# A change to a kernel

A Trainium2 kernel in Tile. Each change is traced through the code before it is run; then its result is given, and at the end why.

## The inputs

From the reference program:

~~~python
kernel_name = 'mk_adj_resnorm_d2_adj_64_948a06'
~~~

The reference program's inputs, by name, type and shape:

~~~text
x: float32 [128, 128, 64]
adj: float32 [128, 128, 128]
L0_gnn_W1: float32 [128, 192]
L0_gnn_b1: float32 [192]
L0_gnn_W2: float32 [192, 64]
L0_gnn_b2: float32 [64]
L1_gnn_W1: float32 [64, 64]
L1_gnn_b1: float32 [64]
L1_gnn_W2: float32 [64, 64]
L1_gnn_b2: float32 [64]
L1_gnn_W_ih: float32 [192, 64]
L1_gnn_b_ih: float32 [192]
L1_gnn_W_hh: float32 [192, 64]
L1_gnn_b_hh: float32 [192]
~~~

## The kernel

This version passes the check below. Parts that the changes do not touch are left out, as marked.

~~~python
from contextlib import ExitStack
import concourse.bass as bass
import concourse.tile as tile
from concourse import mybir
from concourse.masks import make_identity, make_upper_triangular
from concourse._compat import with_exitstack
F32 = mybir.dt.float32
BF16 = mybir.dt.bfloat16
I32 = mybir.dt.int32
AF = mybir.ActivationFunctionType
ALU = mybir.AluOpType
AX = mybir.AxisListType
N = 128
F = 64
H = 192
HC = 96
G = 4
K = 64
W0 = 8
W1 = 4
C = 2
CH = 2
BIGR = 2.0 ** 23
EPS = 1e-5
PER = 100000
TIMETABLE = {
    "load": (-314315,), "masks": (-311269,), "ranks": (-281416, -279535), "degrees": (-308187, -306446),
    "turned": (-216977, -18671), "counts": (-281475,), "offsets": (-278362, -266464, -265598, -235959, -228391),
    "owners": (-114645, -103252), "places": (-216789, -211240),
    "pieces": (-273038, -256927, -256090, -255753, -254760, -253942, -253284, -252972, -247923, -246753, -246417),
    "others": (-48642, -38879), "values0": (-204357, -202299, -202101), "pick0": (-247137, -218030, -194494, -155013),
    "pick1": (-206068, -139567), "over0": (-120619, -120619), "over2": (-131924, -127127), "base0": (-101199,),
    "base1": (-102633,), "base2": (-96559,), "base3": (-101881,), "together0": (-134369, -125773, -76972),
    "sums0": (-73878, -56171, -50536), "joined0": (-65395,), "joined2": (-53183,),
    "together1": (-94218, -93539, -86531), "together2": (-94335, -73037, -68500), "sums2": (-55924, -50305, -47321),
    "together3": (-61616, -60030, -56147), "second": (-42274, -40624, -38722, -25150, -24368, -16967),
    "turn": (-16540, -16540), "message1": (-10666, -8304), "message2": (-6900, -6900), "message3": (-968, 987),
    "gates": (8385, 8385, 8385, 9129, 11738, 16452),
    "update": (29284, 59775, 77080, 90142, 95754, 98858, 188885, 191998, 237400),
    "seed0": (-180512, -155698, -150193, -133964, -129794, -125285, -102887, -97382),
    "gather0": (-179308, -160035, -154379, -146286, -146286, -140618, -129197, -117272, -117053, -111617, -111617,
        -105650, -102042, -100325, -90953, -79402), "keep0": (-169743, -141798, -116680, -101316),
    "reduce": (-153421, -149190, -144739, -137648, -129147, -115457, -108253, -106534, -104490, -97870, -83890,
        -79398), "seed1": (-110899, -97109),
    "gather1": (-110262, -105807, -103429, -100737, -91128, -81296, -75692, -69470), "keep1": (-107690, -84784),
    "reduce1": (-105273, -102912, -99738, -80132, -70830, -63420),
}
SETUP = (-333823, -264135, -222944, -213662, -154103, -8690)
FIRST = {
    "load": (-271395, -221883), "masks": (-232310,), "ranks": (-209286, -196168), "degrees": (-223048, -223048),
    "turned": (-146650, -97829), "counts": (-190683,), "offsets": (-167728, -154503, -154503, -148847, -143308),
    "places": (-127603, -127603),
    "pieces": (-219515, -208038, -199294, -194740, -192183, -189935, -189798, -189169, -188701, -181475, -175675),
    "values0": (-189241, -187451, -179983), "pick0": (-187474, -178440, -165813, -152460),
    "pick1": (-116502, -108854), "over0": (-113117, -111941),
}
@with_exitstack
def adj_resnorm_kernel(
    ctx: ExitStack,
    tc: tile.TileContext,
    x: bass.AP,
    xT: bass.AP,
    adjT: bass.AP,
    w1: bass.AP,
    b1: bass.AP,
# ... lines 66 to 76 left out
):
    nc = tc.nc
    NB = x.shape[1]
    ng = NB // G
    const = ctx.enter_context(tc.tile_pool(name="const", bufs=1))
    ident = const.tile([N, N], F32, name="ident")
    ident_h = const.tile([N, N], BF16, name="ident_h")
    minus = const.tile([N, N], BF16, name="minus")
    upper = const.tile([N, N], F32, name="upper")
    incl = const.tile([N, N], BF16, name="incl")
    incl2 = const.tile([N, N], BF16, name="incl2")
    strict = const.tile([N, N], BF16, name="strict")
    strict_w = const.tile([N, N], BF16, name="strict_w")
    halves = const.tile([N, 2], BF16, name="halves")
    ones_h = const.tile([N, N], BF16, name="ones_h")
    zeros = const.tile([N, 512], BF16, name="zeros")
    nhalf = const.tile([N, G], F32, name="nhalf")
    nseg_all = const.tile([N, NB], BF16, name="nseg_all")
    iota = const.tile([N, N], BF16, name="iota")
    step = const.tile([N, N], BF16, name="step")
    ramp = const.tile([N, W0 + W1, N], BF16, name="ramp")
    wab = const.tile([N, 2, H], F32, name="wab")
    wall = const.tile([N, 2 * H], F32, name="wall")
    w2c = const.tile([N, 2, F], F32, name="w2c")
    b1c = const.tile([N, 2], F32, name="b1c")
    b2bc = const.tile([N, F], F32, name="b2bc")
    NBI = H + 256 + F
    bias = const.tile([N, NBI], F32, name="bias")
    three = const.tile([N, NBI], BF16, name="three")
    bi = const.tile([N, H], F32, name="bi")
    b1r, bias3, gb2 = three[:, 0:H], three[:, H : H + 256], three[:, H + 256 : NBI]
    gw1 = const.tile([N, N], F32, name="gw1")
    gw2 = const.tile([N, N], F32, name="gw2")
    gb1 = const.tile([N, 1], F32, name="gb1")
    wm = const.tile([N, H], F32, name="wm")
    wx = const.tile([N, H], F32, name="wx")
    def each(t, n):
        return t.rearrange("p (o c) -> p o c", o=1).to_broadcast([t.shape[0], n, t.shape[1]])
    def three_rows(cs, piece, at):
        for c in range(3):
            nc.vector.tensor_copy(piece[:, cs], bias[:, cs])
            if c == 0:
                nc.vector.tensor_scalar(three[:, cs], piece[:, cs], at[:, c : c + 1], None, ALU.mult)
            else:
                nc.vector.scalar_tensor_tensor(
                    out=three[:, cs], in0=piece[:, cs], scalar=at[:, c : c + 1], in1=three[:, cs],
                    op0=ALU.mult, op1=ALU.add,
                )
            if c < 2:
                nc.vector.tensor_sub(bias[:, cs], bias[:, cs], piece[:, cs])
    def setup(ps_g, ps_w):
        def spread(t, src):
            nc.sync.dma_start(t, src.rearrange("(o n) -> o n", o=1).to_broadcast(list(t.shape)))
# ... lines 130 to 160 left out
        at = const.tile([N, 3], F32, name="at")
        nc.vector.tensor_add(at, ident[:, 0:3], ident[:, F : F + 3])
        nc.vector.memset(gw1, 0.0)
        nc.vector.memset(gw2, 0.0)
        for i in range(3):
            p = ps_g.tile([N, 2, 512], F32, tag="g", name="pv")
            for c in range(2):
                nc.tensor.matmul(p[:, c, :], ones_h, zeros, start=True, stop=True)
        ips = ps_w.tile([N, N], F32, tag="w", name="ips")
        nc.tensor.matmul(ips, ones_h, strict, start=True, stop=True)
        yield
        nc.vector.tensor_add(wall[0:F, 0:H], wab[0:F, 0, :], wab[0:F, 1, :])
# ... lines 173 to 179 left out
        piece = const.tile([N, NBI], BF16, name="piece")
        three_rows(slice(0, H), piece, at)
        yield
        for t, src in ((gw1, g_w1), (gw2, g_w2)):
            for h in range(2):
                nc.sync.dma_start(t[h * F : (h + 1) * F, h * F : (h + 1) * F], src)
        spread(bi, b_ih)
        spread(bias[:, H + F : H + 256], b_hh)
        spread(bias[:, H + 256 : NBI], g_b2)
        spread(b2bc, b2)
        for h in range(2):
            hs = slice(h * F, (h + 1) * F)
            nc.sync.dma_start(gb1[hs], g_b1.rearrange("(h o) -> h o", o=1))
            nc.sync.dma_start(wm[hs, 0:F], w_ihT[:, 128:H])
            nc.sync.dma_start(wm[hs, F:H], w_ihT[:, 0:128])
            nc.sync.dma_start(wx[hs, :], w_hhT)
        yield
        nc.vector.tensor_copy(bias[:, H : H + F], bi[:, 128:H])
# ... lines 198 to 200 left out
    def wide(t, n, w=F):
        return t.rearrange("p (g o) -> p g o", o=1).to_broadcast([N, n, w])
    def made(s, key, pool, shape, dtype, **how):
        if key not in s:
            s[key] = pool.tile(shape, dtype, **how)
        return s[key]
    def tail_parts(s, work, ps_w, n, store):
        name = s["name"]
        side = nc.vector if name == str(ng - 1) else nc.gpsimd
        def layernorm(y, tag, into):
            stats = work.tile([N, n, 6], F32, tag="st" + tag, name=f"stats{tag}_{name}")
            mv = work.tile([N, n, 2], F32, tag="mv" + tag, name=f"mv{tag}_{name}")
            for i in range(n):
                nc.vector.bn_stats(stats[:, i, :], y[:, i, :])
            for i in range(n):
                nc.vector.bn_aggr(mv[:, i, :], stats[:, i, :])
            yield
            ve = work.tile([N, n], F32, tag="ve" + tag, name=f"ve{tag}_{name}")
            nc.gpsimd.tensor_scalar(ve, mv[:, :, 1], EPS, None, ALU.add)
            nm = work.tile([N, n], F32, tag="nm" + tag, name=f"nm{tag}_{name}")
            nc.gpsimd.tensor_scalar(nm, mv[:, :, 0], -1.0, None, ALU.mult)
            rs = work.tile([N, n], F32, tag="rs" + tag, name=f"rs{tag}_{name}")
            nc.gpsimd.tensor_tensor(rs, ve, nhalf[:, 0:n], ALU.pow)
            yield
            nc.gpsimd.tensor_tensor(nm, nm, rs, ALU.mult)
            yield
            s[into] = work.tile([N, n, F], F32, tag=into, name=f"{into}_{name}")
            for i in range(n):
                nc.scalar.activation(
                    s[into][:, i, :], y[:, i, :], AF.Identity, bias=nm[:, i : i + 1], scale=rs[:, i : i + 1]
                )
        def filler(n):
            if name == str(ng - 1):
                p = s["spare"]
                for i in range(n):
                    nc.tensor.matmul(p, ones_h, zeros, start=True, stop=True)
        def second():
            ps = [ps_w.tile([N, 2, F], F32, tag="w", name=f"pw{name}") for h in range(2)]
            hm = s["hmT"]
            for i in range(n):
                nc.tensor.matmul(ps[i % 2][:, i // 2, :], hm[:, i // 2, i % 2, :], w2c[:, 0, :], start=i < 2, stop=False)
            yield
            for i in range(n):
                hs = slice(i % 2 * F, (i % 2 + 1) * F)
                nc.tensor.matmul(ps[i % 2][:, i // 2, :], hm[hs, i // 2, 2, :], w2c[hs, 1, :], start=False, stop=i >= 2)
            yield
            y = work.tile([N, n, F], F32, tag="y0", name=f"y0_{name}")
            for h in range(2):
                nc.vector.tensor_add(y[:, h:n:2, :], ps[h], s["t4"][:, h:n:2, :])
            filler(9)
            yield from layernorm(y, "0", "x1")
        def turn():
            p = ps_w.tile([N, 2, N], F32, tag="w", name=f"pt{name}")
            for i in range(2):
                nc.tensor.transpose(p[:, i, :], s["x1"][:, 2 * i : 2 * i + 2, :], ident)
            yield
            filler(2)
            s["x1T"] = work.tile([N, 2, N], F32, tag="x1T", name=f"x1T{name}")
            nc.scalar.copy(s["x1T"], p)
        def message1():
            p = ps_w.tile([N, 2, N], F32, tag="w", name=f"pm{name}")
            nc.tensor.matmul(p, gw1, s["x1T"], start=True, stop=True)
            yield
            filler(2)
            s["m1"] = work.tile([N, 2, N], F32, tag="m1", name=f"m1_{name}")
            nc.scalar.activation(s["m1"], p, AF.Relu, bias=gb1)
        def message2():
            p = ps_w.tile([N, n, F], F32, tag="w", name=f"pn{name}")
            nc.tensor.matmul(p, ones_h, each(gb2, n), start=True, stop=False)
            for i in range(2):
                nc.tensor.matmul(p[:, 2 * i : 2 * i + 2, :], s["m1"][:, i, :], gw2, start=False, stop=i == 1)
            yield
            filler(1)
            s["m2"] = work.tile([N, n, F], F32, tag="m2", name=f"m2_{name}")
            nc.scalar.activation(s["m2"], p, AF.Relu)
        def message3():
            p = ps_w.tile([N, 2, N], F32, tag="w", name=f"pa{name}")
            for i in range(2):
                for h in range(2):
                    nc.tensor.matmul(
                        p[h * F : (h + 1) * F, i, :], s["m2"][:, 2 * i + h, :], s["adjT"][:, 2 * i + h, :],
                        start=True, stop=True,
                    )
            yield
            filler(1)
            s["mT"] = work.tile([N, 2, N], F32, tag="mT", name=f"mT{name}")
            nc.scalar.activation(s["mT"], p, AF.Relu)
        def gates():
            ps = [ps_w.tile([N, 2, 256], F32, tag="w", name=f"pg{name}") for h in range(2)]
            hs = [slice(h * F, (h + 1) * F) for h in range(2)]
            for h in range(2):
                nc.tensor.matmul(ps[h], ones_h[hs[h]], each(bias3[hs[h]], 2), start=True, stop=False)
            for i in range(2):
                for h in range(2):
                    nc.tensor.matmul(ps[h][:, i, F:256], s["x1T"][hs[h], i, :], wx[hs[h]], start=False, stop=False)
                for h in range(2):
                    nc.tensor.matmul(ps[h][:, i, 0:H], s["mT"][hs[h], i, :], wm[hs[h]], start=False, stop=i == 1)
                yield
            s["rz"] = work.tile([N, n, 128], F32, tag="rz", name=f"rz{name}")
            s["n"] = work.tile([N, n, F], F32, tag="n", name=f"n_{name}")
            t = work.tile([N, n, F], F32, tag="rh", name=f"rh{name}")
            for h in range(2):
                gs = slice(h, n, 2)
                nc.scalar.activation(s["rz"][:, gs], ps[h][:, :, F:H], AF.Sigmoid)
                yield
                nc.vector.tensor_mul(t[:, gs], s["rz"][:, gs, 0:F], ps[h][:, :, H:256])
                nc.vector.tensor_add(s["n"][:, gs], ps[h][:, :, 0:F], t[:, gs])
                yield
        def update():
            t = work.tile([N, n, F], F32, tag="tn", name=f"tn{name}")
            nc.scalar.activation(t, s["n"], AF.Tanh)
            yield
            a = work.tile([N, n, F], F32, tag="ua", name=f"ua{name}")
            side.tensor_tensor(a, s["x1"], t, ALU.subtract)
            yield
            b = work.tile([N, n, F], F32, tag="ub", name=f"ub{name}")
            side.tensor_tensor(b, a, s["rz"][:, :, F:128], ALU.mult)
            yield
            c = work.tile([N, n, F], F32, tag="uc", name=f"uc{name}")
            side.tensor_tensor(c, b, t, ALU.add)
            yield
            y = work.tile([N, n, F], F32, tag="y1", name=f"y1_{name}")
            side.tensor_tensor(y, c, s["x1"], ALU.add)
            yield
            yield from layernorm(y, "1", "o")
            store(s["o"])
        parts = {"second": second, "turn": turn, "message1": message1, "message2": message2, "message3": message3}
        parts["gates"] = gates
        parts["update"] = update
        return parts
    with ExitStack() as fast:
        loads = fast.enter_context(tc.tile_pool(name="loads", bufs=4))
        prep = fast.enter_context(tc.tile_pool(name="prep", bufs=2))
        main = fast.enter_context(tc.tile_pool(name="main", bufs=4))
        work = fast.enter_context(tc.tile_pool(name="work", bufs=2))
        ps_g = fast.enter_context(tc.tile_pool(name="ps_g", bufs=3, space=bass.MemoryType.PSUM))
        ps_w = fast.enter_context(tc.tile_pool(name="ps_w", bufs=2, space=bass.MemoryType.PSUM))
        def loading(s):
            def part():
                g = s["g"]
                gs = slice(g * G, (g + 1) * G)
                s["adjT"] = loads.tile([N, G, N], F32, tag="adjT", name=f"adjT{g}")
                nc.sync.dma_start(s["adjT"], adjT[:, gs, :])
                if g == 0:
                    yield
                s["xT"] = loads.tile([N, 2, N], F32, tag="xT", name=f"xT{g}")
                for h in range(2):
                    nc.sync.dma_start(s["xT"][h * F : (h + 1) * F], xT[:, g * G + h : (g + 1) * G : 2, :])
                s["x"] = loads.tile([N, G, F], F32, tag="x", name=f"x{g}")
                nc.sync.dma_start(s["x"], x[:, gs, :])
                yield
            return part
        def prep_parts(s):
            g = s["g"]
            def masks():
                s["maskT"] = prep.tile([N, G, N], BF16, tag="maskT", name=f"maskT{g}", bufs=3)
                nc.gpsimd.tensor_scalar(s["maskT"], s["adjT"], 0.0, None, ALU.is_gt)
                yield
            def ranks():
                p = ps_w.tile([N, G, N], F32, tag="w", name=f"pc{g}")
                nc.tensor.matmul(p, incl2, s["maskT"], start=True, stop=True)
                yield
                s["rankT"] = prep.tile([N, G, N], BF16, tag="rankT", name=f"rankT{g}")
                nc.scalar.copy(s["rankT"], p)
            def degrees():
                p = ps_w.tile([N, G, 2], F32, tag="w", name=f"pd{g}")
                for i in range(G):
                    nc.tensor.matmul(p[:, i, :], s["maskT"][:, i, :], halves, start=True, stop=True)
                yield
                s["deg"] = prep.tile([N, G], F32, tag="deg", name=f"deg{g}", bufs=3)
                nc.vector.tensor_reduce(s["deg"], p, AX.X, ALU.add)
                s["larger"] = prep.tile([N, G], F32, tag="larger", name=f"larger{g}")
                nc.vector.tensor_reduce(s["larger"], p, AX.X, ALU.max)
            def counts():
                up = prep.tile([N, G], F32, tag="up", name=f"up{g}")
                less = (W1 - 1) / (2.0 * W1)
                nc.gpsimd.tensor_scalar(up, s["larger"], 1.0 / W1, less - float(W0) / W1, ALU.mult, ALU.add)
                rnd = prep.tile([N, G], F32, tag="rnd", name=f"rnd{g}")
# ... lines 379 to 381 left out
                tot = prep.tile([N, G], F32, tag="tot", name=f"tot{g}")
                nc.gpsimd.tensor_scalar(tot, s["nseg"], 2.0 * W1, 2.0 * W0, ALU.mult, ALU.add)
                s["npad"] = prep.tile([N, G], F32, tag="npad", name=f"npad{g}")
                nc.gpsimd.tensor_tensor(s["npad"], tot, s["deg"], ALU.subtract)
                yield
            def offsets():
                p = ps_w.tile([N, 2, G], F32, tag="w", name=f"po{g}")
                for c, m in enumerate((strict, incl)):
                    nc.tensor.matmul(p[:, c, :], m, s["nseg"], start=True, stop=True)
                yield
                s["woff"] = prep.tile([N, G], BF16, tag="woff", name=f"woff{g}")
                nc.scalar.mul(s["woff"], p[:, 0, :], 2.0 * W1)
                yield
                s["till"] = prep.tile([N, G, N], BF16, tag="till", name=f"till{g}")
                nc.vector.tensor_tensor(s["till"], each(iota, G), wide(p[:, 1, :], G, N), ALU.is_lt)
                yield
                p = s["po"] = ps_w.tile([N, G, N], F32, tag="w", name=f"pp{g}")
                nc.tensor.matmul(p, step, s["till"], start=True, stop=True)
                yield
                s["own"] = prep.tile([N, G, N], BF16, tag="own", name=f"own{g}")
                nc.scalar.copy(s["own"], s["po"])
                s["own32"] = prep.tile([N, G, N], F32, tag="own32", name=f"own32_{g}")
                nc.scalar.copy(s["own32"], s["po"])
            def others():
                s["t4"] = prep.tile([N, G, F], F32, tag="t4", name=f"t4_{g}", bufs=3)
                nc.gpsimd.tensor_tensor(s["t4"], each(b2bc, G), wide(s["deg"], G), ALU.mult)
                yield
                nc.gpsimd.tensor_tensor(s["t4"], s["t4"], s["x"], ALU.add)
            def turned():
                s["rank"] = prep.tile([N, G, N], BF16, tag="rank", name=f"rank{g}")
                nc.sync.dma_start_transpose(s["rank"], s["rankT"].rearrange("p g n -> p (g n)"))
                yield
            def owners():
                t = prep.tile([N, G, N], BF16, tag="ownTh", name=f"ownTh{g}", bufs=1)
                nc.sync.dma_start_transpose(t, s["own"].rearrange("p g n -> p (g n)"))
                yield
                s["ownT"] = prep.tile([N, G, N], F32, tag="ownT", name=f"ownT{g}")
                nc.scalar.copy(s["ownT"], t)
            def places():
                p = ps_w.tile([N, G, N], F32, tag="w", name=f"ps{g}")
# ... lines 422 to 430 left out
                s["place"] = prep.tile([N, G, N], BF16, tag="place", name=f"place{g}")
                nc.scalar.copy(s["place"], p)
            def equal(name, rows, src, first):
                n = rows.stop - rows.start
                nc.vector.tensor_tensor(
                    s[name][:, rows],
                    s[src].rearrange("p (o g) n -> p o g n", o=1).to_broadcast([N, n, G, N]),
                    ramp[:, first : first + n].rearrange("p (n o) r -> p n o r", o=1).to_broadcast([N, n, G, N]),
                    ALU.is_equal,
                )
            def pick0():
                s["pick0"] = prep.tile([N, W0, G, N], BF16, tag="pick0", name=f"pick0_{g}")
                for a in range(0, W0, 2 * C):
                    equal("pick0", slice(a, a + 2 * C), "rankT", a)
                    yield
                v = s["pick0"].rearrange("p (q h c) g n -> p q h c g n", q=2, h=2)
                for q in range(2):
                    nc.vector.tensor_tensor(v[:, q, 1], v[:, q, 1], v[:, q, 0], ALU.subtract)
                    yield
            def pick1():
                s["pick1"] = prep.tile([N, 2 * W1 - 1, G, N], BF16, tag="pick1", name=f"pick1_{g}")
                equal("pick1", slice(0, W1), "place", W0)
                yield
                p = s["pick1"]
                nc.vector.tensor_tensor(p[:, W1:], p[:, 1:W1], p[:, 0 : W1 - 1], ALU.subtract)
                yield
            def projected(ps, cols):
                for i in range(2):
                    for h in range(2):
                        ks = slice(h * F, (h + 1) * F)
                        nc.tensor.matmul(
                            ps[h][:, i, :], s["xT"][ks, i, :], wall[ks, cols], start=i == 0, stop=False,
                            skip_group_check=True,
                        )
            def values():
                ps = [ps_w.tile([N, 2, H], F32, tag="w", name=f"pu{g}") for h in range(2)]
                projected(ps, slice(0, H))
                for h in range(2):
                    ks = slice(h * F, (h + 1) * F)
                    nc.tensor.matmul(ps[h], ones_h[ks], each(b1r[ks], 2), start=False, stop=True, skip_group_check=True)
                yield
                for h in range(2):
                    u = made(s, "u", prep, [N, G, H], F32, tag="u", name=f"u{g}")
                    nc.scalar.copy(u[:, h::2, :], ps[h])
                    yield
            def pieces():
                p = ps_g.tile([N, 2, 512], F32, tag="g", name="pv")
                ps = [view(p)[:, h] for h in range(2)]
                projected(ps, slice(H, 2 * H))
                yield
                b = [prep.tile([N, G, H], BF16, tag=f"b{c}", name=f"b{c}_{g}") for c in range(3)]
                s["b0"], s["b1"], s["b2"] = b
                for c in range(3):
                    for h in range(2):
                        nc.scalar.copy(b[c][:, h::2, :], ps[h])
                        yield
                    for h in range(2 if c < 2 else 0):
                        nc.tensor.matmul(
                            ps[h], minus, b[c][:, h::2, :], start=False, stop=c == 1, skip_group_check=True
                        )
                        yield
            return {
                "masks": masks, "ranks": ranks, "degrees": degrees, "counts": counts, "offsets": offsets,
                "turned": turned, "owners": owners, "places": places, "pieces": pieces, "others": others,
                "pick0": pick0, "pick1": pick1, "values0": values,
            }
        nu = (W0 // C, W1)
        order = [(i, k) for i in range(G) for k in range(nu[0])], [(q, k) for q in range(G // 2) for k in range(nu[1])]
        def view(p):
            return p[:, :, 0 : C * H].rearrange("p c (b h) -> p c b h", b=C)
        def seeds(s, t):
            def part():
                for i, k in order[t]:
                    if k % (CH, W1)[t]:
                        continue
                    p = s["pv", t, i, k // CH if t == 0 else 0] = ps_g.tile([N, 2, 512], F32, tag="g", name="pv")
                    v = view(p)
                    if t:
                        src = s["us", i].rearrange("p (c b) h -> p c b h", c=1)
                    else:
                        src = s["u"][:, i, :].rearrange("p (c b h) -> p c b h", c=1, b=1)
                    nc.scalar.copy(v, src.to_broadcast(list(v.shape)))
                    yield
            return part
        def over(s, i0):
            def part():
                g = s["g"]
                p = ps_w.tile([N, 2, H], F32, tag="w", name=f"pz{g}")
                for i in range(2):
                    nc.tensor.matmul(
                        p[:, i, :], s["own32"][:, i0 + i, :], s["u"][:, i0 + i, :], start=True, stop=True
                    )
                yield
                us = main.tile([N, 2, H], F32, tag="us", name=f"us{g}")
                s["us", i0 // 2] = us
                nc.scalar.copy(us, p)
            return part
        def gathers(s, t):
            def part():
                for i, k in order[t]:
                    v = view(s["pv", t, i, k // CH if t == 0 else 0])
                    for j in range(C):
                        pick, gr = (s["pick1"][:, k and W1 - 1 + k, 2 * i + j, :], 2 * i + j) if t else (s["pick0"][:, C * k + j, i, :], i)
                        for c in range(3):
                            for h in range(2):
                                ks = slice(h * K, (h + 1) * K)
                                nc.tensor.matmul(
                                    v[:, h, j, :], pick[ks], s[f"b{c}"][ks, gr, :],
                                    start=False, stop=c == 2, skip_group_check=True,
                                )
                    yield
            return part
        def kept(s, t, i):
            if t:
                return s["acc1", i]
            return s["acc0", i // 2][:, i % 2]
        def keeps(s, t):
            def part():
                for i in range((G, G // 2)[t]):
                    if t:
                        s["acc1", i] = main.tile([N, 2, C, H], F32, tag="acc1", name=f"acc1_{s['g']}")
                    else:
                        made(s, ("acc0", i // 2), main, [N, 2, 2, C, H], F32, tag="acc0", name=f"acc0_{s['g']}")
                    nc.scalar.activation(kept(s, t, i), view(s["pv", t, i, 0]), AF.Relu)
                    yield
            return part
        def adds(s, t):
            def part():
                for i, k in order[t]:
                    if k:
                        a = kept(s, t, i)
                        nc.vector.scalar_tensor_tensor(
                            out=a, in0=view(s["pv", t, i, k // CH if t == 0 else 0]), scalar=0.0, in1=a,
                            op0=ALU.max, op1=ALU.add,
                        )
                        yield
            return part
        def base(s, i):
            def part():
                nb = s["nb", i] = main.tile([N, H], F32, tag="nb", name=f"nb{s['g']}")
                nc.scalar.activation(nb, s["u"][:, i, :], AF.Relu, scale=s["npad"][:, i : i + 1])
                yield
            return part
        def together(s, i):
            def part():
                f = kept(s, 0, i)
                nc.gpsimd.tensor_tensor(f[:, 0], f[:, 0], f[:, 1], ALU.add)
                yield
                nc.gpsimd.tensor_tensor(f[:, 0, 0], f[:, 0, 0], f[:, 0, 1], ALU.add)
                yield
                fs = made(s, ("fs", i // 2), main, [N, 2, H], F32, tag="fs", name=f"fs{s['g']}")
                nc.gpsimd.tensor_tensor(fs[:, i % 2], f[:, 0, 0], s["nb", i], ALU.subtract)
                yield
            return part
        def joined(s, q):
            def part():
                f = kept(s, 1, q)
                nc.gpsimd.tensor_tensor(f[:, 0], f[:, 0], f[:, 1], ALU.add)
                yield
            return part
        def sums(s, i0):
            def part():
                g, q = s["g"], i0 // 2
                p = ps_w.tile([N, 3, N], F32, tag="w", name=f"ph{g}")
                fs = s["fs", q].rearrange("p b h -> p (b h)")
                for i, c in ((0, 0), (1, 2), (2, 1)):
                    nc.tensor.matmul(
                        p[:, i, :], fs[:, c * N : (c + 1) * N], ident, start=i == 0, stop=False, is_transpose=True,
                        skip_group_check=True,
                    )
                yield
                a = kept(s, 1, q)
                for i in range(2):
                    nc.tensor.matmul(
                        p[:, i, :], a[:, 0, i, i * F : i * F + N], s["ownT"][:, i0 + i, :], start=False, stop=True,
                        skip_group_check=True,
                    )
                for i in range(2):
                    nc.tensor.matmul(
                        p[i * F : (i + 1) * F, 2, :], a[:, 0, i, (1 - i) * N : (1 - i) * N + F], s["ownT"][:, i0 + i, :],
                        start=False, stop=True, skip_group_check=True,
                    )
                yield
                hmT = made(s, "hmT", main, [N, 2, 3, N], F32, tag="hmT", name=f"hmT{g}", bufs=2)
                nc.scalar.copy(hmT[:, q], p)
            return part
        def spare(s):
            def part():
                s["spare"] = ps_g.tile([N, 2, 512], F32, tag="g", name="spare")[:, 0, :]
                yield
            return part
        states = [{"g": g, "name": str(g)} for g in range(ng)]
        def storer(g):
            return lambda o: nc.sync.dma_start(out[:, g * G : (g + 1) * G, :], o)
        plan = {}
        name, g, run = "setup", -1, setup(ps_g, ps_w)
        for t in SETUP:
            plan.setdefault(t, []).append(run)
        for g in range(ng):
            s = states[g]
            parts = {"load": loading(s), **prep_parts(s), **tail_parts(s, work, ps_w, G, storer(g))}
            for t in range(2):
                parts.update({f"seed{t}": seeds(s, t), f"gather{t}": gathers(s, t), f"keep{t}": keeps(s, t)})
                parts["reduce" if t == 0 else "reduce1"] = adds(s, t)
            if g == ng - 1:
                parts["spare"] = spare(s)
            for i in range(G):
                parts.update({f"base{i}": base(s, i), f"together{i}": together(s, i)})
            for i in (0, 2):
                parts.update({f"over{i}": over(s, i), f"sums{i}": sums(s, i), f"joined{i}": joined(s, i // 2)})
            if g == ng - 1:
                plan.setdefault(g * PER + TIMETABLE["reduce"][-1] + 1, []).append(parts["spare"]())
            for name, times in TIMETABLE.items():
                if g == 0 and name in FIRST:
                    times = FIRST[name] + times[len(FIRST[name]) :]
                run = parts[name]()
                for t in times:
                    plan.setdefault(g * PER + t, []).append(run)
        with tc.manual_schedule():
            for t in sorted(plan):
                for run in plan[t]:
                    next(run, None)
    with ExitStack() as slow:
        one = slow.enter_context(tc.tile_pool(name="one", bufs=1))
        ps_o = slow.enter_context(tc.tile_pool(name="ps_o", bufs=1, space=bass.MemoryType.PSUM))
        ps_t = slow.enter_context(tc.tile_pool(name="ps_t", bufs=2, space=bass.MemoryType.PSUM))
        pt = ps_o.tile([1, NB], F32, name="pt")
        nc.tensor.matmul(pt, ones_h[:, 0:1], nseg_all, start=True, stop=True)
        most = one.tile([1, 1], F32, name="most")
        nc.vector.tensor_reduce(most, pt, AX.X, ALU.max)
        most_i = one.tile([1, 1], I32, name="most_i")
        nc.vector.tensor_copy(most_i, most)
        flag = nc.values_load(most_i, min_val=0, max_val=N * N)
        with tc.If(flag > N):
            with tc.For_i(0, NB, 1) as b:
                bs = bass.ds(b, 1)
                s = {"name": "d", "adjT": one.tile([N, G, N], F32, name="d_adjT")}
                hmT = s["hmT"] = one.tile([N, 2, 3, N], F32, name="d_hmT")
                s["t4"] = one.tile([N, G, F], F32, name="d_t4")
                for t in (s["adjT"], hmT, s["t4"]):
                    nc.vector.memset(t, 0.0)
                nc.sync.dma_start(s["adjT"][:, 0:1], adjT[:, bs, :])
                s["x"] = one.tile([N, 1, F], F32, name="d_x")
                nc.sync.dma_start(s["x"], x[:, bs, :])
                dxT = one.tile([F, 1, N], F32, name="d_xT")
                nc.sync.dma_start(dxT, xT[:, bs, :])
                maskT = one.tile([N, N], BF16, name="d_maskT")
                nc.vector.tensor_scalar(maskT, s["adjT"][:, 0, :], 0.0, None, ALU.is_gt)
                pm = ps_o.tile([N, N], BF16, tag="m", name="d_pm")
                nc.tensor.transpose(pm, maskT, ident_h)
                mask = one.tile([N, N], BF16, name="d_mask")
                nc.vector.tensor_copy(mask, pm)
                deg = one.tile([N, 1], F32, name="d_deg")
                nc.vector.tensor_reduce(deg, mask, AX.X, ALU.add)
                pd = ps_o.tile([N, N], F32, tag="d", name="d_pd")
                nc.tensor.matmul(pd, ones_h, maskT, start=True, stop=True)
                degb = one.tile([N, N], F32, name="d_degb")
                nc.vector.tensor_copy(degb, pd)
                cs = [slice(0, N), slice(0, F)]
                u, nu, v, total = [], [], [], []
                for c in range(2):
                    k = cs[c].stop
                    for what, at in ((u, c * N), (v, H + c * N)):
                        p = ps_o.tile([N, N], F32, tag="d", name="d_p")
                        nc.tensor.matmul(p[cs[c]], wall[0:F, at : at + k], dxT[:, 0, :], start=True, stop=True)
                        t = one.tile([k, N], F32, name=f"d_uv{at}")
# ... lines 697 to 701 left out
                    t = one.tile([k, N], F32, name=f"d_nu{c}")
                    nc.vector.tensor_scalar_mul(t, u[c], -1.0)
                    nu.append(t)
                    total.append(one.tile([k, N], F32, name=f"d_acc{c}"))
                for j in range(N):
                    m = ps_o.tile([N, N], F32, tag="j", name="d_m", bufs=3)
                    nc.tensor.matmul(m, ident_h[:, j : j + 1].to_broadcast([N, N]), mask, start=True, stop=True)
                    for c in range(2):
                        o = one.tile([cs[c].stop, N], F32, tag=f"junk{c}", name="d_junk", bufs=2)
# ... lines 711 to 714 left out
                for c in range(2):
                    t = one.tile([cs[c].stop, N], F32, tag=f"nd{c}", name="d_nd")
# ... lines 717 to 725 left out
def kernel(**inputs):
# ... lines 727 to 752 left out
    for name, v in laid:
        v = np.ascontiguousarray(v)
        arrays[f"in_{name}_dram"] = v
        args.append(
            nc.dram_tensor(f"in_{name}_dram", v.shape, mybir.dt.from_np(v.dtype), kind="ExternalInput").ap()
        )
    nb = a["x"].shape[0]
    args.append(nc.dram_tensor("out_dram", (N, nb, F), F32, kind="ExternalOutput").ap())
# ... lines 761 to 765 left out
~~~

## The check

Each version is built for the chip and then run in the instruction-level simulator with its race detector on. The run must end, and the outputs must be finite and agree with the reference within bounds. A version can fail by a data race, a semaphore race, a deadlock, NaN or inf, wrong values, a read of memory that it has not written, or a refusal by the build. The simulator fills memory that was never written with NaN and refuses most reads of bytes that still belong to an earlier tile. Tile gives a tile its slot at its first write; tiles of one tag take their slots in the order in which the code first writes them, while other ready work may be reordered; a deadlock over slots is found when the kernel is built.

## Change 1, to the kernel above

~~~diff
--- before.py
+++ after.py
@@ -24,35 +24,41 @@
 EPS = 1e-5
 PER = 100000
 TIMETABLE = {
-    "load": (-314315,), "masks": (-311269,), "ranks": (-281416, -279535), "degrees": (-308187, -306446),
-    "turned": (-216977, -18671), "counts": (-281475,), "offsets": (-278362, -266464, -265598, -235959, -228391),
-    "owners": (-114645, -103252), "places": (-216789, -211240),
-    "pieces": (-273038, -256927, -256090, -255753, -254760, -253942, -253284, -252972, -247923, -246753, -246417),
-    "others": (-48642, -38879), "values0": (-204357, -202299, -202101), "pick0": (-247137, -218030, -194494, -155013),
-    "pick1": (-206068, -139567), "over0": (-120619, -120619), "over2": (-131924, -127127), "base0": (-101199,),
-    "base1": (-102633,), "base2": (-96559,), "base3": (-101881,), "together0": (-134369, -125773, -76972),
-    "sums0": (-73878, -56171, -50536), "joined0": (-65395,), "joined2": (-53183,),
-    "together1": (-94218, -93539, -86531), "together2": (-94335, -73037, -68500), "sums2": (-55924, -50305, -47321),
-    "together3": (-61616, -60030, -56147), "second": (-42274, -40624, -38722, -25150, -24368, -16967),
-    "turn": (-16540, -16540), "message1": (-10666, -8304), "message2": (-6900, -6900), "message3": (-968, 987),
-    "gates": (8385, 8385, 8385, 9129, 11738, 16452),
-    "update": (29284, 59775, 77080, 90142, 95754, 98858, 188885, 191998, 237400),
-    "seed0": (-180512, -155698, -150193, -133964, -129794, -125285, -102887, -97382),
-    "gather0": (-179308, -160035, -154379, -146286, -146286, -140618, -129197, -117272, -117053, -111617, -111617,
-        -105650, -102042, -100325, -90953, -79402), "keep0": (-169743, -141798, -116680, -101316),
-    "reduce": (-153421, -149190, -144739, -137648, -129147, -115457, -108253, -106534, -104490, -97870, -83890,
-        -79398), "seed1": (-110899, -97109),
-    "gather1": (-110262, -105807, -103429, -100737, -91128, -81296, -75692, -69470), "keep1": (-107690, -84784),
-    "reduce1": (-105273, -102912, -99738, -80132, -70830, -63420),
+    "load": (-374155,), "masks": (-371858,), "ranks": (-359377, -359144), "degrees": (-369319, -367849),
+    "turned": (-272568, -171369), "counts": (-333387,), "offsets": (-310900, -305943, -303488, -292051, -285534),
+    "owners": (-153741, -131732), "places": (-270818, -268534),
+    "pieces": (-333718, -314824, -313814, -310191, -307850, -307567, -306941, -306158, -304141, -301647, -297445),
+    "others": (-209792, -151063), "values0": (-277700, -277635, -275480),
+    "pick0": (-320732, -302387, -282581, -212470), "pick1": (-264046, -174794), "over0": (-187960, -184290),
+    "over2": (-185520, -182217), "base0": (-167649,), "base1": (-162372,), "base2": (-164467,), "base3": (-167914,),
+    "together0": (-192391, -176074, -152715), "sums0": (-135068, -121634, -119241, -112824), "joined0": (-123048,),
+    "joined2": (-118176,), "together1": (-152595, -149638, -144598), "together2": (-138498, -136957, -119891),
+    "sums2": (-106974, -105339, -103492, -102357), "together3": (-118393, -118393, -118207),
+    "second": (-101830, -101830, -95538, -87073, -83594, -80961), "turn": (-71249, -69447),
+    "message1": (-68165, -67985), "message2": (-66138, -64498), "message3": (-64168, -63125),
+    "gates": (-61275, -60655, -60562, -60317, -60317, -59857),
+    "update": (-28741, -17657, -15933, 2994, 5175, 17014, 40040, 59482, 73748),
+    "second_a": (-111100, -110015, -107069, -106567, -103378, -99663), "turn_a": (-92426, -81714),
+    "message1_a": (-77007, -70724), "message2_a": (-67059, -65898), "message3_a": (-64395, -63864),
+    "gates_a": (-2585, 1906, 7556, 8397, 14259, 14787),
+    "update_a": (31311, 98242, 403034, 540592, 1029378, 1397305, 1422534, 2329328, 3382657),
+    "seed0": (-239029, -208652, -204666, -193414, -193414, -184279, -167332, -163359),
+    "gather0": (-236595, -215481, -206970, -203094, -202533, -193838, -186392, -183598, -181405, -172481, -169740,
+        -166341, -163928, -161205, -159527, -145074), "keep0": (-218713, -195286, -179448, -161724),
+    "reduce": (-209107, -203867, -196740, -190891, -186219, -180588, -169406, -168830, -166160, -161020, -158388,
+        -143709), "seed1": (-174669, -161027),
+    "gather1": (-170052, -167751, -164502, -162019, -160643, -157628, -136154, -128967), "keep1": (-168203, -159725),
+    "reduce1": (-166795, -164060, -161924, -149299, -134445, -118338),
 }
-SETUP = (-333823, -264135, -222944, -213662, -154103, -8690)
+LAST = ("second_a", "turn_a", "message1_a", "message2_a", "message3_a", "gates_a", "update_a")
+SETUP = (-385974, -327363, -291126, -281259, -225667, -75165)
 FIRST = {
-    "load": (-271395, -221883), "masks": (-232310,), "ranks": (-209286, -196168), "degrees": (-223048, -223048),
-    "turned": (-146650, -97829), "counts": (-190683,), "offsets": (-167728, -154503, -154503, -148847, -143308),
-    "places": (-127603, -127603),
-    "pieces": (-219515, -208038, -199294, -194740, -192183, -189935, -189798, -189169, -188701, -181475, -175675),
-    "values0": (-189241, -187451, -179983), "pick0": (-187474, -178440, -165813, -152460),
-    "pick1": (-116502, -108854), "over0": (-113117, -111941),
+    "load": (-287111, -272305), "masks": (-279478,), "ranks": (-272173, -266612), "degrees": (-258449, -257828),
+    "turned": (-188322, -105244), "counts": (-244130,), "offsets": (-216625, -212945, -212777, -205972, -195707),
+    "places": (-185210, -182042),
+    "pieces": (-270553, -265591, -263742, -257675, -254043, -249305, -246306, -243488, -243290, -240054, -221265),
+    "values0": (-244645, -244472, -237344), "pick0": (-236759, -233220, -233160, -207088),
+    "pick1": (-177321, -171760), "over0": (-195488, -187431),
 }
 @with_exitstack
 def adj_resnorm_kernel(
@@ -204,8 +210,9 @@
         if key not in s:
             s[key] = pool.tile(shape, dtype, **how)
         return s[key]
-    def tail_parts(s, work, ps_w, n, store):
-        name = s["name"]
+    def tail_parts(g, work, ps_w, n, store, lo=0, fill=True):
+        name = g["name"]
+        s = {}
         side = nc.vector if name == str(ng - 1) else nc.gpsimd
         def layernorm(y, tag, into):
             stats = work.tile([N, n, 6], F32, tag="st" + tag, name=f"stats{tag}_{name}")
@@ -230,71 +237,71 @@
                     s[into][:, i, :], y[:, i, :], AF.Identity, bias=nm[:, i : i + 1], scale=rs[:, i : i + 1]
                 )
         def filler(n):
-            if name == str(ng - 1):
-                p = s["spare"]
+            if fill and name == str(ng - 1):
+                p = g["spare"]
                 for i in range(n):
                     nc.tensor.matmul(p, ones_h, zeros, start=True, stop=True)
         def second():
-            ps = [ps_w.tile([N, 2, F], F32, tag="w", name=f"pw{name}") for h in range(2)]
-            hm = s["hmT"]
+            ps = [ps_w.tile([N, n // 2, F], F32, tag="w", name=f"pw{name}") for h in range(2)]
+            hm = g["hmT"]
             for i in range(n):
-                nc.tensor.matmul(ps[i % 2][:, i // 2, :], hm[:, i // 2, i % 2, :], w2c[:, 0, :], start=i < 2, stop=False)
+                nc.tensor.matmul(ps[i % 2][:, i // 2, :], hm[:, (lo + i) // 2, i % 2, :], w2c[:, 0, :], start=i < 2, stop=False)
             yield
             for i in range(n):
                 hs = slice(i % 2 * F, (i % 2 + 1) * F)
-                nc.tensor.matmul(ps[i % 2][:, i // 2, :], hm[hs, i // 2, 2, :], w2c[hs, 1, :], start=False, stop=i >= 2)
+                nc.tensor.matmul(ps[i % 2][:, i // 2, :], hm[hs, (lo + i) // 2, 2, :], w2c[hs, 1, :], start=False, stop=i >= n - 2)
             yield
             y = work.tile([N, n, F], F32, tag="y0", name=f"y0_{name}")
             for h in range(2):
-                nc.vector.tensor_add(y[:, h:n:2, :], ps[h], s["t4"][:, h:n:2, :])
+                nc.vector.tensor_add(y[:, h:n:2, :], ps[h], g["t4"][:, lo + h : lo + n : 2, :])
             filler(9)
             yield from layernorm(y, "0", "x1")
         def turn():
-            p = ps_w.tile([N, 2, N], F32, tag="w", name=f"pt{name}")
-            for i in range(2):
+            p = ps_w.tile([N, n // 2, N], F32, tag="w", name=f"pt{name}")
+            for i in range(n // 2):
                 nc.tensor.transpose(p[:, i, :], s["x1"][:, 2 * i : 2 * i + 2, :], ident)
             yield
             filler(2)
-            s["x1T"] = work.tile([N, 2, N], F32, tag="x1T", name=f"x1T{name}")
+            s["x1T"] = work.tile([N, n // 2, N], F32, tag="x1T", name=f"x1T{name}")
             nc.scalar.copy(s["x1T"], p)
         def message1():
-            p = ps_w.tile([N, 2, N], F32, tag="w", name=f"pm{name}")
+            p = ps_w.tile([N, n // 2, N], F32, tag="w", name=f"pm{name}")
             nc.tensor.matmul(p, gw1, s["x1T"], start=True, stop=True)
             yield
             filler(2)
-            s["m1"] = work.tile([N, 2, N], F32, tag="m1", name=f"m1_{name}")
+            s["m1"] = work.tile([N, n // 2, N], F32, tag="m1", name=f"m1_{name}")
             nc.scalar.activation(s["m1"], p, AF.Relu, bias=gb1)
         def message2():
             p = ps_w.tile([N, n, F], F32, tag="w", name=f"pn{name}")
             nc.tensor.matmul(p, ones_h, each(gb2, n), start=True, stop=False)
-            for i in range(2):
-                nc.tensor.matmul(p[:, 2 * i : 2 * i + 2, :], s["m1"][:, i, :], gw2, start=False, stop=i == 1)
+            for i in range(n // 2):
+                nc.tensor.matmul(p[:, 2 * i : 2 * i + 2, :], s["m1"][:, i, :], gw2, start=False, stop=i == n // 2 - 1)
             yield
             filler(1)
             s["m2"] = work.tile([N, n, F], F32, tag="m2", name=f"m2_{name}")
             nc.scalar.activation(s["m2"], p, AF.Relu)
         def message3():
-            p = ps_w.tile([N, 2, N], F32, tag="w", name=f"pa{name}")
-            for i in range(2):
+            p = ps_w.tile([N, n // 2, N], F32, tag="w", name=f"pa{name}")
+            for i in range(n // 2):
                 for h in range(2):
                     nc.tensor.matmul(
-                        p[h * F : (h + 1) * F, i, :], s["m2"][:, 2 * i + h, :], s["adjT"][:, 2 * i + h, :],
+                        p[h * F : (h + 1) * F, i, :], s["m2"][:, 2 * i + h, :], g["adjT"][:, lo + 2 * i + h, :],
                         start=True, stop=True,
                     )
             yield
             filler(1)
-            s["mT"] = work.tile([N, 2, N], F32, tag="mT", name=f"mT{name}")
+            s["mT"] = work.tile([N, n // 2, N], F32, tag="mT", name=f"mT{name}")
             nc.scalar.activation(s["mT"], p, AF.Relu)
         def gates():
-            ps = [ps_w.tile([N, 2, 256], F32, tag="w", name=f"pg{name}") for h in range(2)]
+            ps = [ps_w.tile([N, n // 2, 256], F32, tag="w", name=f"pg{name}") for h in range(2)]
             hs = [slice(h * F, (h + 1) * F) for h in range(2)]
             for h in range(2):
-                nc.tensor.matmul(ps[h], ones_h[hs[h]], each(bias3[hs[h]], 2), start=True, stop=False)
-            for i in range(2):
+                nc.tensor.matmul(ps[h], ones_h[hs[h]], each(bias3[hs[h]], n // 2), start=True, stop=False)
+            for i in range(n // 2):
                 for h in range(2):
                     nc.tensor.matmul(ps[h][:, i, F:256], s["x1T"][hs[h], i, :], wx[hs[h]], start=False, stop=False)
                 for h in range(2):
-                    nc.tensor.matmul(ps[h][:, i, 0:H], s["mT"][hs[h], i, :], wm[hs[h]], start=False, stop=i == 1)
+                    nc.tensor.matmul(ps[h][:, i, 0:H], s["mT"][hs[h], i, :], wm[hs[h]], start=False, stop=i == n // 2 - 1)
                 yield
             s["rz"] = work.tile([N, n, 128], F32, tag="rz", name=f"rz{name}")
             s["n"] = work.tile([N, n, F], F32, tag="n", name=f"n_{name}")
@@ -340,12 +347,13 @@
                 g = s["g"]
                 gs = slice(g * G, (g + 1) * G)
                 s["adjT"] = loads.tile([N, G, N], F32, tag="adjT", name=f"adjT{g}")
-                nc.sync.dma_start(s["adjT"], adjT[:, gs, :])
+                q = nc.scalar if g == 0 else nc.sync
+                q.dma_start(s["adjT"], adjT[:, gs, :])
                 if g == 0:
                     yield
                 s["xT"] = loads.tile([N, 2, N], F32, tag="xT", name=f"xT{g}")
                 for h in range(2):
-                    nc.sync.dma_start(s["xT"][h * F : (h + 1) * F], xT[:, g * G + h : (g + 1) * G : 2, :])
+                    q.dma_start(s["xT"][h * F : (h + 1) * F], xT[:, g * G + h : (g + 1) * G : 2, :])
                 s["x"] = loads.tile([N, G, F], F32, tag="x", name=f"x{g}")
                 nc.sync.dma_start(s["x"], x[:, gs, :])
                 yield
@@ -605,6 +613,7 @@
                         p[:, i, :], a[:, 0, i, i * F : i * F + N], s["ownT"][:, i0 + i, :], start=False, stop=True,
                         skip_group_check=True,
                     )
+                yield
                 for i in range(2):
                     nc.tensor.matmul(
                         p[i * F : (i + 1) * F, 2, :], a[:, 0, i, (1 - i) * N : (1 - i) * N + F], s["ownT"][:, i0 + i, :],
@@ -620,15 +629,21 @@
                 yield
             return part
         states = [{"g": g, "name": str(g)} for g in range(ng)]
-        def storer(g):
-            return lambda o: nc.sync.dma_start(out[:, g * G : (g + 1) * G, :], o)
+        def storer(g, lo=0):
+            return lambda o: nc.sync.dma_start(out[:, g * G + lo : g * G + lo + o.shape[1], :], o)
         plan = {}
         name, g, run = "setup", -1, setup(ps_g, ps_w)
         for t in SETUP:
             plan.setdefault(t, []).append(run)
         for g in range(ng):
             s = states[g]
-            parts = {"load": loading(s), **prep_parts(s), **tail_parts(s, work, ps_w, G, storer(g))}
+            parts = {"load": loading(s), **prep_parts(s)}
+            if g < ng - 1:
+                parts.update(tail_parts(s, work, ps_w, G, storer(g)))
+            else:
+                early = tail_parts(s, work, ps_w, 2, storer(g), fill=False)
+                parts.update({f"{k}_a": v for k, v in early.items()})
+                parts.update(tail_parts(s, work, ps_w, 2, storer(g, 2), lo=2))
             for t in range(2):
                 parts.update({f"seed{t}": seeds(s, t), f"gather{t}": gathers(s, t), f"keep{t}": keeps(s, t)})
                 parts["reduce" if t == 0 else "reduce1"] = adds(s, t)
@@ -641,6 +656,8 @@
             if g == ng - 1:
                 plan.setdefault(g * PER + TIMETABLE["reduce"][-1] + 1, []).append(parts["spare"]())
             for name, times in TIMETABLE.items():
+                if name not in parts:
+                    continue
                 if g == 0 and name in FIRST:
                     times = FIRST[name] + times[len(FIRST[name]) :]
                 run = parts[name]()
~~~

### Trace

1. The hunks, in order.
 - `TIMETABLE`, `SETUP` and `FIRST` get new times; seven `_a` names are added; `LAST` is defined and not used in the printed lines. This reorders all of `ps_g` (3 slots), `ps_w` (2 slots) and the SBUF tags.
 - `tail_parts(g, ..., lo=0, fill=True)` keeps its own `s = {}`; `hmT`, `t4`, `adjT` and `spare` come from `g`; literal 2s become `n // 2`.
 - `loading` puts group 0's `adjT` and `xT` on `nc.scalar`.
 - `sums` gains a `yield`.
 - `storer` takes `lo`; the last group, L, runs two tails with n=2; names missing from `parts` are skipped.

2. Do the generators get enough calls? `sums` now has three yields, so four calls; `sums0` and `sums2` have four times. `second` needs 6 and has 6; `update` needs 9 and has 9. With n=4 `gates` reaches its last add on call 6. With n=2 it does so on call 5 (14259). Every part finishes.

3. Names in the tail. `x1`, `x1T`, `m1`, `m2`, `mT`, `rz`, `n`, `o` are written and read in the local `s`. `g["hmT"]`, `g["t4"]`, `g["adjT"]` are set by `sums`, `others`, `loading`; the d_ path sets the same three before its tail. Lines 717 to 725, with the slow call, are left out.

4. Shapes at n=2. `ps[h]` is [128,1,64] and `t4[:, lo + h : lo + n : 2]`... with lo=2 and n=2 gives 2:4:2 and 3:4:2, one graph each. `(lo + i) // 2` is 1 for the late half and 0 for the early. `start=i < 2` opens both banks, and `stop=i >= n - 2` closes both. `turn` transposes [128, 2·64] once. `message3` reads `adjT` 0,1 or 2,3. Stores cover 0:2 and 2:4. Each PSUM output is at most 512 fp32, the one-bank limit in the Trainium skill's PSUM page.

5. Can `ps_w` lock, two slots? Steady phase per period, first write to last read: second ×2 [-101830,-95538]; offsets' pp [-92051,-85534]; over0 [-87960,-84290]; over2 [-85520,-82217]; values ×2 [-77700,-77635 / -75480]; turn [-71249,-69447]; places [-70818,-68534]; degrees [-69319,-67849]; message1 [-68165,-67985]; message2 [-66138,-64498]; message3 [-64168,-63125]; gates ×2 [-61275,-60317 / -59857]; ranks [-59377,-59144]; sums0 [-35068,-12824]; offsets' po [-10900,-3488]; sums2 [-6974,-2357]; second [-1830]. Each starts after the one two before it ends. The tightest is over2, 14 units after pp. The interior of `places` is partly left out.

6. Group 0 differs: ranks0 -272173..-266612, degrees1 -269319..-267849, ranks1 -259377, degrees0 -258449, values0 -244645..-237344, po0 -216625..-212777, po1 -210900..-203488, pp0 -205972..-195707, over0 -195488..-187431, pp1 -192051..-185534, over2 -185520..-182217, places0 -185210..-182042, values1 -177700. Again never a third live tile.

7. Last group, with the `_a` parts: sums0 ends -112824, then second_a ×2 [-111100,-107069], sums2 [-106974,-102357], second ×2 [-101830,-95538], turn_a [-92426,-81714], message1_a [-77007,-70724], turn [-71249,-69447], message1 [-68165,-67985], message2_a [-67059,-65898], message2 [-66138,-64498], message3_a [-64395,-63864], message3 [-64168,-63125], gates ×2 from -61275, gates_a from -2585. Each again follows the end of the one two before; group L-1 uses nothing here after -159857. No slot cycle.

8. `ps_g`, three slots. Seeds: T0 [-239029,-209107], next group's pieces [-233718,-197445], T1 [-208652,-196740], T2 [-204666,-190891], T3 [-193414,-180588], T4 [-193414,-169406], T5 [-184279,-166160], U0 [-174669,-161924], T6 [-167332,-161020], T7 [-163359,-143709], U1 [-161027,-118338], then the next T0 at -139029. The previous group's U1 ends -218338, before T1. All fit. Group 0's pieces end at -221265, also before T1. `spare` is first written at -95538, after U1.

9. Would a running sum be read at the wrong time? The same bank grows between reads. i=0: gather -236595, keep -218713, gather -215481, reduce -209107, gather -206970, reduce -203867, gather -203094, reduce -196740. Last, i=3: -163928, -161724, -161205, -161020, -159527, -158388, -145074, -143709. Second stage q=1: -160643, -159725, -157628, -149299, -136154, -134445, -128967, -118338. Alternation holds in each.

10. Producers in group 0. `u` for graphs 0,2 comes at -244472, before seed -239029; graphs 1,3 at -237344, before -204666. `b2` h=0 comes at -240054, before gather -236595; h=1 at -221265, before -202533. Pick rows 2,3 are differenced at -233160, before -215481; rows 6,7 at -207088, before -203094. `own32` at -195707 precedes over0 at -195488. `ownT` at -131732 precedes sums' second call at -121634.

11. Setup interleaving: parts of `setup` are left out. The passing version read `wall` after its third slot, so it is done by then; now that is -291126, before pieces -270553. `gb2` was first read after slot 6, which is now -75165, before message1 -68165. `ranks` still follows slot 4 (-281259), and `others` follows slot 5.

12. SBUF tags. `work`, two slots: L-1's `x1` is last read at -94825; early `x1` is written at -99663 into L-2's slot (freed -194825), late `x1` at -80961, after L-1's. L-1's `y1` ends -26252, before 5175; its `o` is written at -26252, before 73748. `b0` spans -314824 to -128967, 185857 of 200000; `pick0` 175658; `npad` 171015. `nb`: the prior four are read by -118207, before -67914. `t4`, `hmT` and `adjT` have room.

13. The load: a DMA from ACT is HWDGE, as the Trainium skill's DMA page says, plain and uncast. Group 1's `xT` (-274155) precedes group 0's (-272305); four slots take either order. `masks` at -279478 follows `adjT` at -287111. Tile orders readers behind the DMA's completion.

14. The added `yield` in `sums` splits an accumulation. Tiles in between occupy the other slot, and two live tiles never share a bank, so no foreign `start` clears its bits.

15. Weighing: nothing fails in the printed lines. The riskiest access is the late `x1` against group L-1's; the `update` slot 5175 (fifth call, -94825 relative) before -80961 closes it. Residual risk sits in the unseen setup, places and slow-tail lines. A pass is forecast.

Verdict before the run: it passes the check (chance of passing: 91 in 100).

### Result

The version passed the check. It also gave the right result on a Trainium2 chip.

## Why change 1 passed

A near version deadlocked:

~~~text
DeadlockException: Deadlock detected!
Tile pu1_386 (needed by I-388, InstMatmult from kernel.py::465) is waiting for a slot of tag 'w' of pool 'ps_w' (bufs=2); all of that tag's slots are held by pu1_385, pz0_286.
If the tiles on a line above must be live at the same time, raise bufs= for their tag or give some of them another tag.
  line 772, in kernel: with tile.TileContext(nc) as tc:
~~~

From that version to this one:

~~~diff
--- before.py
+++ after.py
@@ -23,37 +23,41 @@
 BIGR = 2.0 ** 23
 EPS = 1e-5
-PER = 10000
+PER = 100000
 TIMETABLE = {
-    "load": (-19000,), "masks": (-7000,), "ranks": (-2500, -2500), "degrees": (-5000, -4800), "turned": (-1200, -1000),
-    "counts": (-3000,), "offsets": (-800, -700, 500, 600, 700), "owners": (13600, 13800),
-    "places": (4500, 4800), "pieces": (2200, 2300, 2301, 2302, 2303, 2304, 2305, 2306, 2307, 2308, 2309), "others": (14000, 15000),
-    "values0": (-900, -850, -800),
-    "pick0": (-500, 2500, 4600, 5000), "pick1": (5000, 6300),
-    "over0": (7500,), "over2": (12000,),
-    "base0": (8000,), "base1": (8100,), "base2": (8200,), "base3": (8300,),
-    "together0": (14000, 14100, 14200), "sums0": (18100, 18150, 18170, 18200), "joined0": (15500,), "joined2": (19500,),
-    "together1": (15500, 15700, 15900), "together2": (17400, 17500, 17600), "sums2": (19600, 19700, 19750, 19800),
-    "together3": (19100, 19200, 19300),
-    "second": (20000, 20500, 20600, 20700, 20800, 20900), "turn": (21000, 21050), "message1": (21100, 21150),
-    "message2": (21200, 21250), "message3": (21300, 22000), "gates": (26000, 26200, 26400, 26600, 26700, 26800),
-    "update": (28000, 28100, 29000, 30000, 33000, 38000, 44000, 48000, 60000),
-    "second_a": (18210, 18710, 18810, 18910, 19010, 19110),
-    "turn_a": (19210, 19260),
-    "message1_a": (19310, 19360),
-    "message2_a": (19410, 19460),
-    "message3_a": (19510, 20210),
-    "gates_a": (24210, 24410, 24610, 24810, 24910, 25010),
-    "update_a": (26210, 26310, 27210, 28210, 31210, 36210, 42210, 46210, 58210),
-    "seed0": (8400, 9400, 10900, 11900, 13400, 14400, 15900, 16900), "gather0": (8500, 9000, 9500, 10000, 11000, 11500, 12000, 12500, 13500, 14000, 14500, 15000, 16000, 16500, 17000, 17500), "keep0": (8750, 11250, 13750, 16250), "reduce": (9250, 9750, 10250, 11750, 12250, 12750, 14250, 14750, 15250, 16750, 17250, 17750),
-    "seed1": (12200, 17200), "gather1": (12300, 12700, 13100, 13500, 17300, 17700, 18100, 18500), "keep1": (12500, 17500), "reduce1": (12900, 13300, 13700, 17900, 18300, 18700),
+    "load": (-374155,), "masks": (-371858,), "ranks": (-359377, -359144), "degrees": (-369319, -367849),
+    "turned": (-272568, -171369), "counts": (-333387,), "offsets": (-310900, -305943, -303488, -292051, -285534),
+    "owners": (-153741, -131732), "places": (-270818, -268534),
+    "pieces": (-333718, -314824, -313814, -310191, -307850, -307567, -306941, -306158, -304141, -301647, -297445),
+    "others": (-209792, -151063), "values0": (-277700, -277635, -275480),
+    "pick0": (-320732, -302387, -282581, -212470), "pick1": (-264046, -174794), "over0": (-187960, -184290),
+    "over2": (-185520, -182217), "base0": (-167649,), "base1": (-162372,), "base2": (-164467,), "base3": (-167914,),
+    "together0": (-192391, -176074, -152715), "sums0": (-135068, -121634, -119241, -112824), "joined0": (-123048,),
+    "joined2": (-118176,), "together1": (-152595, -149638, -144598), "together2": (-138498, -136957, -119891),
+    "sums2": (-106974, -105339, -103492, -102357), "together3": (-118393, -118393, -118207),
+    "second": (-101830, -101830, -95538, -87073, -83594, -80961), "turn": (-71249, -69447),
+    "message1": (-68165, -67985), "message2": (-66138, -64498), "message3": (-64168, -63125),
+    "gates": (-61275, -60655, -60562, -60317, -60317, -59857),
+    "update": (-28741, -17657, -15933, 2994, 5175, 17014, 40040, 59482, 73748),
+    "second_a": (-111100, -110015, -107069, -106567, -103378, -99663), "turn_a": (-92426, -81714),
+    "message1_a": (-77007, -70724), "message2_a": (-67059, -65898), "message3_a": (-64395, -63864),
+    "gates_a": (-2585, 1906, 7556, 8397, 14259, 14787),
+    "update_a": (31311, 98242, 403034, 540592, 1029378, 1397305, 1422534, 2329328, 3382657),
+    "seed0": (-239029, -208652, -204666, -193414, -193414, -184279, -167332, -163359),
+    "gather0": (-236595, -215481, -206970, -203094, -202533, -193838, -186392, -183598, -181405, -172481, -169740,
+        -166341, -163928, -161205, -159527, -145074), "keep0": (-218713, -195286, -179448, -161724),
+    "reduce": (-209107, -203867, -196740, -190891, -186219, -180588, -169406, -168830, -166160, -161020, -158388,
+        -143709), "seed1": (-174669, -161027),
+    "gather1": (-170052, -167751, -164502, -162019, -160643, -157628, -136154, -128967), "keep1": (-168203, -159725),
+    "reduce1": (-166795, -164060, -161924, -149299, -134445, -118338),
 }
 LAST = ("second_a", "turn_a", "message1_a", "message2_a", "message3_a", "gates_a", "update_a")
-SETUP = (-8001, -7999, -7610, -7370, -700, -690)
+SETUP = (-385974, -327363, -291126, -281259, -225667, -75165)
 FIRST = {
-    "load": (-8003, -8002), "masks": (-7580,), "ranks": (-7520, -7515), "degrees": (-7389, -7388), "counts": (-7387,),
-    "offsets": (-7372, -7371, -7370, -7369, -7369), "turned": (-7359, -7358),
-    "values0": (-7368, -7367, -7367), "pieces": (-7366, -7365, -7364, -7364, -7363, -7363, -7363, -7363, -7363, -7363, -7363),
-    "places": (-7357, -7356), "pick0": (-7512, -7365, -7364, -7364),
-    "pick1": (-7352, -7352), "over0": (-7349,),
+    "load": (-287111, -272305), "masks": (-279478,), "ranks": (-272173, -266612), "degrees": (-258449, -257828),
+    "turned": (-188322, -105244), "counts": (-244130,), "offsets": (-216625, -212945, -212777, -205972, -195707),
+    "places": (-185210, -182042),
+    "pieces": (-270553, -265591, -263742, -257675, -254043, -249305, -246306, -243488, -243290, -240054, -221265),
+    "values0": (-244645, -244472, -237344), "pick0": (-236759, -233220, -233160, -207088),
+    "pick1": (-177321, -171760), "over0": (-195488, -187431),
 }
 @with_exitstack
@@ -525,6 +529,8 @@
                         p[:, i, :], s["own32"][:, i0 + i, :], s["u"][:, i0 + i, :], start=True, stop=True
                     )
-                s["us", i0 // 2] = p
-                yield
+                yield
+                us = main.tile([N, 2, H], F32, tag="us", name=f"us{g}")
+                s["us", i0 // 2] = us
+                nc.scalar.copy(us, p)
             return part
         def gathers(s, t):
~~~

The place most easily broken is tag `w` of `ps_w`, with two slots. `values` writes its two `pu` tiles by turns in one call (`ps[0]`, `ps[1]`, then `ps[0]` again), so it needs both slots at once.

The guard is `nc.scalar.copy(us, p)` in `over`: its second call is the last read of `pz`, and `seeds` later reads `us` in SBUF. Counted modulo `PER`, as in step 5, `pz` lives [-87960,-84290] and [-85520,-82217], and the two `pu` tiles start at -77700.

The near version had `s["us", i0 // 2] = p`, so `pz0` stayed live until `seed1` read it at 12200. Group 0's `over0` ran at -7349 and group 1's `values0` at 10000 - 900 = 9100. One `pu1` took the free slot and the second waited for a read issued later. The message names this: `pu1_386` waits while `pu1_385` and `pz0_286` hold both slots.

The new times alone would not save it: both `pz` tiles would stay live to `seed1` at -174669 and -161027, past the next `values0` at -177700 (not run). The deciding rule, one tag sharing `bufs` slots until the last reader, is the builder's, as the message shows. Change 1 leaves the copy alone but retimes every tile around it.

The trace in hindsight. Step 5 decided it: it ends both `pz` tiles at `over`'s second call, before `values` takes two slots, and finds the 14-unit gap between `pp` and `over2`. It did not quote the copy that makes those lives short, and step 15 named the late `x1` as riskiest instead. Steps 6 to 8 carry the slot count through group 0, the last group and `ps_g`. The result settles, as far as the check exercises them, the doubts over the interior of `places`, the slow tail and the interleaving of `setup`, which steps 3, 5 and 11 left on unprinted lines.

To carry over. When a hand-made timetable over a two-slot PSUM tag is rewritten, run each tile from first write to last read, wherever that read stands, and check that a part needing both slots at once never comes before the read that frees one.
